# A change to a kernel

A Trainium2 kernel in raw Bass for eight cores. Each change is traced through the code before it is run; then its result is given, and at the end why.

## The inputs

From the reference program:

~~~python
kernel_name = 'mk_sandwich_d1_jaxref_1024_84814b'
def setup_inputs(seed: int = 0):
    np.random.seed(seed)
    _w = jnp.asarray
    def _L0_attn_setup():
        import jax, jax.numpy as jnp
        import numpy as np
        HIDDEN = 1024
        HEADS = 16
        HEAD_DIM = HIDDEN // HEADS
        SCALE = HEAD_DIM ** (-0.5)
        EPS = 1e-06
        key = jax.random.key(seed)
        k1, k2, k3, k4, k5 = jax.random.split(key, 5)
        B, S = (2, 2048)
        std = HIDDEN ** (-0.5)
        return {'x': jax.random.normal(k1, (B, S, HIDDEN), dtype=jnp.float32), 'Wq': jax.random.normal(k2, (HIDDEN, HIDDEN), dtype=jnp.float32) * std, 'Wk': jax.random.normal(k3, (HIDDEN, HIDDEN), dtype=jnp.float32) * std, 'Wv': jax.random.normal(k4, (HIDDEN, HIDDEN), dtype=jnp.float32) * std, 'Wo': jax.random.normal(k5, (HIDDEN, HIDDEN), dtype=jnp.float32) * std}
    _L0_attn_in = _L0_attn_setup()
    def _L0_ffn_setup():
        import jax, jax.numpy as jnp
        import numpy as np
        D_IN, D_HID = (1024, 4096)
        def _ternary(key, shape):
            return jax.random.randint(key, shape, -1, 2).astype(jnp.float32)
        def _tlin(x, w, s):
            return jnp.einsum('bsi,oi->bso', x, w) * s
        key = jax.random.key(seed)
        ks = jax.random.split(key, 12)
        inv = lambda fan: 1.0 / np.sqrt(fan).astype(np.float32)
        return {'x': jax.random.normal(ks[0], (4, 2048, D_IN), dtype=jnp.float32), 'w1_w': _ternary(ks[1], (D_HID, D_IN)), 'w1_s': jax.random.uniform(ks[2], (D_HID,), dtype=jnp.float32) * inv(D_IN), 'w2_w': _ternary(ks[3], (D_HID, D_IN)), 'w2_s': jax.random.uniform(ks[4], (D_HID,), dtype=jnp.float32) * inv(D_IN), 'h1_w': _ternary(ks[5], (D_HID, D_HID)), 'h1_s': jax.random.uniform(ks[6], (D_HID,), dtype=jnp.float32) * inv(D_HID), 'h2_w': _ternary(ks[7], (D_HID, D_HID)), 'h2_s': jax.random.uniform(ks[8], (D_HID,), dtype=jnp.float32) * inv(D_HID), 'w3_w': _ternary(ks[9], (D_IN, D_HID)), 'w3_s': jax.random.uniform(ks[10], (D_IN,), dtype=jnp.float32) * inv(D_HID)}
    _L0_ffn_in = _L0_ffn_setup()
    _d = {
        "L0_attn_x": _L0_attn_in["x"],
        "L0_attn_Wq": _L0_attn_in["Wq"],
        "L0_attn_Wk": _L0_attn_in["Wk"],
        "L0_attn_Wv": _L0_attn_in["Wv"],
        "L0_attn_Wo": _L0_attn_in["Wo"],
        "L0_ffn_w1_w": _L0_ffn_in["w1_w"],
        "L0_ffn_w1_s": _L0_ffn_in["w1_s"],
        "L0_ffn_w2_w": _L0_ffn_in["w2_w"],
        "L0_ffn_w2_s": _L0_ffn_in["w2_s"],
        "L0_ffn_h1_w": _L0_ffn_in["h1_w"],
        "L0_ffn_h1_s": _L0_ffn_in["h1_s"],
        "L0_ffn_h2_w": _L0_ffn_in["h2_w"],
        "L0_ffn_h2_s": _L0_ffn_in["h2_s"],
        "L0_ffn_w3_w": _L0_ffn_in["w3_w"],
        "L0_ffn_w3_s": _L0_ffn_in["w3_s"],
    }
    _x0 = _d["L0_attn_x"]
    _d["L0_attn_x"] = jax.random.normal(jax.random.fold_in(jax.random.key(seed), 1), (2, 8192, 1024), dtype=_x0.dtype)
    del _x0
    return _d
~~~

## The kernel

This version passes the check below. Parts that the changes do not touch are left out, as marked.

~~~python
import numpy as np
from contextlib import ExitStack
import concourse.bass as bass
import concourse.mybir as mybir
from concourse.bass_utils import run_bass_kernel_spmd
F32 = mybir.dt.float32
BF16 = mybir.dt.bfloat16
AF = mybir.ActivationFunctionType
ALU = mybir.AluOpType
D, NH, DH, NCD, DHID, NCH = 1024, 16, 64, 8, 4096, 32
S_ALL, T_OWN = 8192, 2048
QT = 512
NQT = T_OWN // QT
BLK = 512
NBLK = S_ALL // BLK
NKC = S_ALL // 128
CK = 1024
NCK = S_ALL // CK
EPS_LN = 1e-5
EPS_ATT = 1e-6
ATT_SCALE = DH ** -0.5
INV_SQRT2 = 0.7071067811865476
WO0, W12_0, H1_0, H2_0, W3_0, NWB = 0, 2, 18, 50, 82, 90
ENGS = ("pe", "act", "dve", "sy", "gp")
class Item:
    def __init__(self, cost, fn, blk=None, last=False):
        self.w, self.fn, self.blk, self.last = cost, fn, blk, last
class Builder:
    def __init__(self):
        self.nc = bass.Bass("TRN2", target_bir_lowering=False)
        self.ctx = ExitStack()
        self.streams = {e: [] for e in ENGS}
        self.sems, self.cnt = {}, {}
        self.waited = {e: {} for e in ENGS}
    def sem(self, name):
        self.sems[name] = self.ctx.enter_context(self.nc.semaphore(name))
        self.cnt[name] = 0
        return name
    def emit(self, eng, fn, waits=(), inc=None, n=1):
        need = {}
        for s, v in waits:
# ... lines 42 to 49 left out
        def closure(e, fn=fn, wl=wl, h=h, n=n):
            for hw, v in wl:
                e.wait_ge(hw, v)
            fn(e).then_inc(h, n)
        self.streams[eng].append(closure)
        return (inc, self.cnt[inc])
    def dma(self, eng, dst, src, sem, waits=()):
        return self.emit(eng, lambda e: e.dma_start(dst, src), waits, inc=sem, n=16)
    def act(self, out, in_, func, waits, **more):
        return self.emit("act", lambda e: e.activation(out, in_, func, **more), waits)
    def now(self, *engs):
        return [(s, self.cnt[s]) for s in engs if self.cnt[s] > 0]
    def put_off(self, ticks, fn):
        if ticks:
            self.steps.append((self.ticks + ticks, fn))
        else:
            fn()
    def tick(self):
        self.ticks += 1
        due = [fn for t, fn in self.steps if t <= self.ticks]
        self.steps = [(t, fn) for t, fn in self.steps if t > self.ticks]
        for fn in due:
            fn()
    def place(self, name, cols, dtype, off_kb, parts=128):
        off = int(off_kb * 1024)
        t = self.nc.alloc_sbuf_tensor_at(name, [parts, cols], dtype, offset=self.base + off)
        return t
    def tensors(self):
        nc = self.nc
        def din(n, s):
            return nc.dram_tensor(n, s, F32, kind="ExternalInput").ap()
# ... lines 81 to 88 left out
        self.out = nc.dram_tensor("out", [NQT, NCD, 128, QT], F32, kind="ExternalOutput").ap()
        self.K_sc = nc.dram_tensor("K_sc", [NCD, 128, S_ALL], BF16).ap()
        self.V_sc = nc.dram_tensor("V_sc", [NCD, 128, S_ALL], BF16).ap()
        self.Q_sc = nc.dram_tensor("Q_sc", [NQT, NCD, 128, QT], BF16).ap()
        self.y1_sc = nc.dram_tensor("y1_sc", [NQT, NCD, 128, QT], F32).ap()
        self.slab = self.ctx.enter_context(nc.sbuf_tensor("slab", [128, 207 * 1024], mybir.dt.uint8))
        self.base = nc.sbuf_base - 207 * 1024
        P = self.place
# ... lines 97 to 110 left out
        def sm(name, cols, dtype=F32):
            nonlocal small
            t = P(name, cols, dtype, small)
            small += -(-cols * (4 if dtype == F32 else 2) // 32) * 32 / 1024
            return t
        self.onesb = sm("onesb", 128, BF16)
        self.onesf = sm("onesf", 128)
        self.idt = sm("idt", 128)
# ... lines 119 to 123 left out
        self.s3b = sm("s3b", 8)
        self.epsl = sm("epsl", 8)
        self.mva = sm("mva", 2 * NKC)
        self.bns = [sm(f"bns{i}", 12) for i in range(2)]
        self.dg = [sm(f"dg{i}", 128) for i in range(2)]
        o = 43.0
        assert small <= o, small
        b = o
        self.wf = {}
        self.wbf = {n: P(n + "b", NCD * D, BF16, b + 16 * i) for i, n in enumerate(("wq", "wk", "wv"))}
        self.xTb = [P(f"xTb{i}", NCD * BLK, BF16, b + 48 + 8 * i) for i in range(2)]
        self.xrb = [P(f"xrb{i}", D, F32, b + 64 + 4 * i) for i in range(2)]
        self.kblk = [P(f"kblk{i}", NCD * BLK, BF16, b + 72 + 8 * i) for i in range(2)]
        self.vblk = [P(f"vblk{i}", NCD * BLK, BF16, b + 88 + 8 * i) for i in range(2)]
        self.oacc = P("oacc", NCD * QT, F32, b + 104)
        self.rsacc = P("rsacc", NCD // 2 * 1024, F32, b + 120)
        self.rs64 = P("rs64", NCD // 2 * QT, F32, b + 136)
        self.q0 = P("q0", NCD * QT, BF16, b + 152)
        self.qst = [P("qst0", QT, BF16, b + 160), P("qst1", QT, BF16, b + 163)]
        self.Rb = [P("Rb0", QT, F32, b + 161), P("Rb1", QT, F32, 24)]
        self.stgB = P("stgB", NCD * D, F32, b + 88)
        self.stgA = P("stgA", NCD * D, F32, b + 120)
        self.io = [P(f"io{i}", QT, F32, b + 2 * i) for i in range(4)]
        self.y1b = P("y1b", NCD * QT, BF16, b + 8)
        self.ln2 = P("ln2", NCD * QT, BF16, b + 8)
        self.wring = [P(f"wring{i}", 4096, BF16, b + 16 + 8 * i) for i in range(3)]
        self.tmp = [P(f"tmp{i}", QT, F32, b + 40 + 2 * i) for i in range(4)]
        self.asq = P("asq", NCD * 2 * QT, BF16, b + 48)
        self.y1 = P("y1", NCD * QT, F32, b + 48)
        self.kring = [P(f"kring{i}", CK, BF16, b + 64 + 2 * i) for i in range(4)]
        self.fb1 = P("fb1", NCH * QT, BF16, b + 72)
        self.fb2 = P("fb2", NCH * QT, BF16, b + 104)
        self.f = P("f", NCD * QT, BF16, b + 104)
        self.fsq = P("fsq", NCD * QT, BF16, b + 112)
        self.tmp += [P(f"tmp{i}", QT, F32, b + 136 + 2 * (i - 4)) for i in (4, 5)]
        self.y1sq = [P(f"y1sq{i}", QT, BF16, b + (140 + i if i < 4 else 156 + i)) for i in range(NCD)]
        self.vring = [P(f"vring{i}", CK, BF16, b + 144 + 2 * i) for i in range(4)]
        self.lnm = [P(f"lnm{i}", QT, F32, b + 152 + 2 * i) for i in range(2)]
        self.lnr = [P(f"lnr{i}", QT, F32, b + 156 + 2 * i) for i in range(2)]
        self.rsx = P("rsx", QT, F32, b + 154)
        self.xs = [P(f"xs{i}", QT, F32, b + (64 if i < 4 else 136) + 2 * i) for i in range(NCD)]
        self.qst8 = [P(f"qst8_{i}", QT, BF16, 12 + i) for i in range(8)]
        ps = lambda n, c: self.ctx.enter_context(nc.psum_tensor(n, [128, c], F32))
        self.psS = ps("psS", 2048)
        self.psO = ps("psO", 512)
        self.psF = [ps(f"psF{i}", 512) for i in range(3)]
    def semaphores(self):
        names = ["pe", "act", "dve", "gp", "ld_c", "ld_wf0", "ld_wf1", "ld_wf2", "ld_wf3", "ld_wv0", "ld_wv1", "ld_wv2",
                 "ld_wv3", "ld_wq0", "ld_wq1", "ld_wq2", "ld_wq3",
                 "ld_x0", "ld_x1", "ld_r0", "ld_r1", "ld_w0", "ld_w1", "ld_w2",
                 "ld_k0", "ld_k1", "ld_k2", "ld_k3", "ld_v0", "ld_v1", "ld_v2", "ld_v3", "ld_q0", "ld_q1",
                 "ld_i0", "ld_i1", "ld_i2", "ld_i3", "st_k0", "st_k1", "st_v0", "st_v1", "st_q0", "st_q1", "st_q2", "st_q3", "st_q4", "st_q5", "st_q6", "st_q7", "st_y",
                 "st_o0", "st_o1", "st_o2", "st_o3"]
        for s in names:
            self.sem(s)
    def bank(self):
        i = self.fq.pop(0)
        return i, self.f_free[i]
    def give(self, i, waits):
        self.f_free[i] = list(waits)
        self.fq.append(i)
    def tslot(self):
        i = self.tn % 6
        self.tn += 1
        return i, self.t_free[i]
    def start(self):
        E = self.emit
        self.fq, self.f_free = [0, 1, 2], [[], [], []]
        E("gp", lambda e: e.memset(self.onesb[:], 1.0))
        E("gp", lambda e: e.memset(self.onesf[:], 1.0))
        self.ones_ok = [E("gp", lambda e: e.memset(self.epsl[:], EPS_LN))]
        self.xfree = [[], []]
        self.load_x(0)
        toks = {}
        quarter = [slice(i * 2 * D, (i + 1) * 2 * D) for i in range(4)]
        toks["wk"] = [self.dma("sy", self.stgA[:, sl], self.wqkv["wk"][:, sl], f"ld_wf{i}")
                      for i, sl in enumerate(quarter)]
        self.rfree = [[], []]
        self.xr_tok = {}
        for t in range(2):
            self.load_r(t)
        toks["wv"] = [self.dma("sy", self.stgB[:, sl], self.wqkv["wv"][:, sl], f"ld_wv{i}")
                      for i, sl in enumerate(quarter)]
        for src, dst in ((self.s1, self.s1b), (self.s2, self.s2b), (self.hs1, self.hs1b),
                         (self.hs2, self.hs2b), (self.ident, self.idt)):
            self.dma("sy", dst[:], src, "ld_c")
        self.c_ok = [self.dma("sy", self.s3b[:], self.s3, "ld_c")]
        self.w_ok["wk"] = self.fold(self.stgA, self.wbf["wk"], toks["wk"], 0)
        for t in range(2):
            self.stats_tile(t)
        toks["wq"] = [self.dma("sy", self.stgA[:, sl], self.wqkv["wq"][:, sl], f"ld_wq{i}", self.w_ok["wk"])
                      for i, sl in enumerate(quarter)]
        self.load_x(1, toks["wv"][-1:])
        items = self.proj_items(0)
        for it in items[:6]:
            it.fn()
        for t in range(2, 4):
            self.stats_tile(t)
# ... lines 222 to 237 left out
        self.stats_rows(4, 8)
        for src, e_, h_ in ((self.hs1b, self.he1, self.hh1), (self.hs2b, self.he2, self.hh2)):
            E("dve", lambda e, s=src, d=e_: e.tensor_scalar_mul(d[:], s[:], INV_SQRT2), self.c_ok)
            E("dve", lambda e, s=src, d=h_: e.tensor_scalar_mul(d[:], s[:], 0.5), self.c_ok)
    def fold(self, stg, dst, toks, slot):
        o = slot * 1024
        for ic in range(NCD):
            sl = slice(ic * D, (ic + 1) * D)
            cv = self.act(dst[:, sl], stg[:, sl], AF.Copy, [toks[ic // 2]])
            for h in range(2):
                last = self.emit("pe", lambda e, ic=ic, h=h: e.matmul(
                    self.psS[:, o + h * 512:o + h * 512 + 512], self.onesb[:],
                    dst[:, ic * D + h * 512: ic * D + h * 512 + 512],
                    start=(ic == 0), stop=(ic == NCD - 1)), [cv] + self.ones_ok + self.s_free[slot])
        toks = []
        for g in range(4):
            sums = bass.AP(self.psS, o + g * 256, [[2048, 128], [0, NCD], [1, 256]])
            cols = lambda t, g=g: bass.AP(t, g * 256, [[NCD * D, 128], [D, NCD], [1, 256]])
            toks.append(self.emit("dve", lambda e, sums=sums, cols=cols: e.scalar_tensor_tensor(
                cols(dst), sums, -1.0 / D, cols(stg), ALU.mult, ALU.add), [last]))
        self.s_free[slot] = [toks[-1]]
        return toks
    def load_x(self, b, waits=()):
        p = b % 2
        src = self.xT[b if b < NBLK else b - NBLK + 2]
        self.xtok[b] = self.dma("gp", self.xTb[p][:], src, f"ld_x{p}", self.xfree[p] + list(waits))
    def load_r(self, t):
        p = t % 2
        self.xr_tok[t] = self.dma("sy", self.xrb[p][:], self.xr[t], f"ld_r{p}", self.rfree[p])
    def stats_tile(self, t):
        p = t % 2
        E = self.emit
        for h in range(2):
            E("dve", lambda e, h=h: e.bn_stats(self.bns[p][:, h * 6:h * 6 + 6],
                                               self.xrb[p][:, h * 512:h * 512 + 512]), [self.xr_tok[t]])
        self.rfree[p] = self.now("dve")
        if t + 2 < NKC:
            self.load_r(t + 2)
        self.var_ok = E("dve", lambda e: e.bn_aggr(self.mva[:, 2 * t:2 * t + 2], self.bns[p][:, 0:12]),
                        self.now("dve"))
    def stats_rows(self, t0, t1):
        var = bass.AP(self.mva, 2 * t0 + 1, [[2 * NKC, 128], [2, t1 - t0]])
        a = self.act(self.rv[:, t0:t1], var, AF.Ln, [self.var_ok] + self.ones_ok, bias=self.epsl[:, 0:1])
        a = self.act(self.rv[:, t0:t1], self.rv[:, t0:t1], AF.Exp, [a], scale=-0.5)
        d = self.emit("dve", lambda e: e.tensor_scalar_mul(self.rk[:, t0:t1], self.rv[:, t0:t1], ATT_SCALE), [a])
        for t in range(t0, t1):
            self.r_ok[t] = [a, d]
    def proj_items(self, pos):
        E = self.emit
# ... lines 287 to 290 left out
        def k_item(oc):
            bk, fw = self.bank()
            def mm(e):
                for ic in range(NCD):
                    i = e.matmul(self.psF[bk][:], self.wbf["wk"][:, ic * D + oc * 128: ic * D + oc * 128 + 128],
                                 x[:, ic * BLK:(ic + 1) * BLK], start=(ic == 0), stop=(ic == NCD - 1))
                return i
            t = E("pe", mm, [self.xtok[pos], self.w_ok["wk"][oc // 2]] + fw)
            kb = self.kblk[p][:, oc * BLK:(oc + 1) * BLK]
            if pos == 0:
                d = self.act(kb, self.psF[bk][:], AF.Copy, [t])
            else:
                d = E("dve", lambda e: e.tensor_copy(kb, self.psF[bk][:]), [t] + self.kfree[p])
            self.give(bk, [d])
            if oc == NCD - 1:
                self.k_ok[b] = [d]
                dst = bass.AP(self.K_sc.tensor, b * BLK, [[S_ALL, 128], [128 * S_ALL, NCD], [1, BLK]])
                src = bass.AP(self.kblk[p], 0, [[NCD * BLK, 128], [BLK, NCD], [1, BLK]])
                self.k_st[b] = self.dma("sy", dst, src, f"st_k{p}", [d])
        def v_item(tk, oh):
            bk, fw = self.bank()
            tg = b * 4 + tk
            def mm(e):
                for ic in range(NCD):
                    i = e.matmul(self.psF[bk][:], x[:, ic * BLK + tk * 128: ic * BLK + tk * 128 + 128],
                                 self.wbf["wv"][:, ic * D + oh * 512: ic * D + oh * 512 + 512],
                                 start=(ic == 0), stop=(ic == NCD - 1))
                return i
            t = E("pe", mm, [self.xtok[pos], self.w_ok["wv"][2 * oh + 1]] + fw)
            dst = bass.AP(self.vblk[p], (oh * 4) * BLK + tk * 128, [[NCD * BLK, 128], [BLK, 4], [1, 128]])
            src = bass.AP(self.psF[bk], 0, [[512, 128], [128, 4], [1, 128]])
            a = self.act(dst, src, AF.Copy, [t] + self.vfree[p] + self.r_ok[tg], scale=self.rv[:, tg:tg + 1])
            self.give(bk, [a])
            if (tk, oh) == (3, 1):
                self.v_ok[b] = [a]
                dst = bass.AP(self.V_sc.tensor, b * BLK, [[S_ALL, 128], [128 * S_ALL, NCD], [1, BLK]])
                src = bass.AP(self.vblk[p], 0, [[NCD * BLK, 128], [BLK, NCD], [1, BLK]])
                self.v_st[b] = self.dma("sy", dst, src, f"st_v{p}", [a])
                if b >= 2:
                    self.x_done(pos)
        Rb = self.Rb[pos % 2]
        rst = {}
        def r_diag(j):
            tg = b * 4 + j
            i = j % 2
            rst[j] = E("dve", lambda e: e.tensor_scalar_mul(self.dg[i][:], self.idt[:], self.rv[:, tg:tg + 1]),
                       self.c_ok + self.r_ok[tg] + self.dg_free[i])
        def r_mm(j, fw):
            i, bk = j % 2, rst["bk"]
            t = E("pe", lambda e: e.matmul(self.psF[bk][:, j * 128:(j + 1) * 128], self.onesf[:], self.dg[i][:],
                                           start=True, stop=True), [rst[j]] + self.ones_ok + fw)
            self.dg_free[i] = [t]
            return t
        def r_a():
            r_diag(0)
            r_diag(1)
        def r_b():
            rst["bk"], fw = self.bank()
            r_mm(0, fw)
            r_mm(1, fw)
            r_diag(2)
            r_diag(3)
        def r_c():
            r_mm(2, [])
            t = r_mm(3, [])
            a = self.act(Rb[:], self.psF[rst["bk"]][:], AF.Copy, [t] + self.rb_free[pos % 2])
            self.give(rst["bk"], [a])
            self.rb_ok[pos % 2] = [a]
        def q_item(oc):
            bk, fw = self.bank()
            def mm(e):
                for ic in range(NCD):
                    i = e.matmul(self.psF[bk][:], self.wbf["wq"][:, ic * D + oc * 128: ic * D + oc * 128 + 128],
                                 x[:, ic * BLK:(ic + 1) * BLK], start=(ic == 0), stop=(ic == NCD - 1))
                return i
            t = E("pe", mm, [self.xtok[pos], self.w_ok["wq"][oc // 2]] + fw)
            if b == 0:
                d = E("dve", lambda e: e.tensor_mul(self.q0[:, oc * QT:(oc + 1) * QT], self.psF[bk][:], Rb[:]),
                      [t] + self.rb_ok[pos % 2])
                self.q0_ok = [d]
            else:
                i = oc % 2 if pos < NBLK else oc
                dst = (self.qst if pos < NBLK else self.qst8)[i]
                d = E("dve", lambda e: e.tensor_mul(dst[:], self.psF[bk][:], Rb[:]),
                      [t] + self.rb_ok[pos % 2] + self.qst_free[i])
                self.qst_free[i] = [self.dma("sy", self.Q_sc[b, oc], dst[:], f"st_q{i}", [d])]
            self.give(bk, [d])
            self.rb_free[pos % 2] = [d]
# ... lines 379 to 381 left out
        if pos < NBLK:
            for oc in range(NCD):
                items.append(Item(8, lambda oc=oc: k_item(oc)))
            for tk in range(4):
                for oh in range(2):
# ... lines 387 to 392 left out
    def x_done(self, b):
        self.xfree[b % 2] = self.now("pe")
        if b + 2 < NBLK + 2:
            self.load_x(b + 2)
    def att_batch(self, kt, koff, k_w, vt, voff, v_w, q_ap, q_w, kcg, first, last, add, done, evac=None,
                  rs=None):
        E = self.emit
# ... lines 400 to 404 left out
            def mm(e, j=j):
                for h in range(2):
                    i = e.matmul(self.psS[:, j * 1024 + h * 512: j * 1024 + h * 512 + 512],
                                 kt[h * 64:h * 64 + 64, koff + j * 128: koff + j * 128 + 128],
                                 q_ap[h * 64:h * 64 + 64], start=True, stop=True)
                return i
# ... lines 411 to 448 left out
    def att_close(self):
        prev, self.pend = self.pend, None
        if prev is not None:
            prev()
    def adds(self, dst, fresh):
        def add(wt, sig):
            E = self.emit
            if fresh:
                return E("dve", lambda e: e.tensor_tensor(dst, wt[:, 0:1024], wt[:, 1024:2048], ALU.add),
                         [sig[1]] + self.acc_w)
            d = E("dve", lambda e: e.tensor_tensor(dst, dst, wt[:, 0:1024], ALU.add), [sig[0]] + self.now("dve"))
            return E("dve", lambda e: e.tensor_tensor(dst, dst, wt[:, 1024:2048], ALU.add), [sig[1], d])
        return add
    def normalise(self, hp, sums, s_w, o_src, o_w, more=None):
        E = self.emit
        st = {}
        def high():
            st["a"] = self.act(self.rhi[:], sums, AF.Copy, s_w + self.rh_free)
        def low():
            st["d"] = E("dve", lambda e: e.tensor_tensor(self.rlo[:], sums, self.rhi[:], ALU.subtract),
                        [st["a"]] + self.rh_free)
            self.acc_w = [st["a"], st["d"]]
        def total():
            bk, fw = self.bank()
            def mm(e):
                for h in range(2):
                    for s, r in enumerate((self.rhi, self.rlo)):
                        i = e.matmul(self.psF[bk][h * 64:h * 64 + 64, :], self.onesb[:, 0:64],
                                     r[:, h * 512:h * 512 + 512], start=(s == 0), stop=(s == 1))
                return i
# ... lines 479 to 488 left out
        def divide():
            r = E("dve", lambda e: e.reciprocal(self.rec[:], self.rec[:]), [st["r"]])
            r = E("dve", lambda e: e.tensor_mul(self.obuf[:, hp * QT:(hp + 1) * QT], o_src, self.rec[:]),
                  [r] + o_w + self.ob_free)
            self.rec_free = [r]
            self.otmp_free = [r]
            self.ob_ok = [r]
            self.n_norm += 1
        for k, fn in enumerate((high, low, total, divide)):
            self.put_off(k + 1, fn)
    def att0_block(self, b):
        E = self.emit
        p = b % 2
        end = b == NBLK - 1
# ... lines 503 to 507 left out
            def plus(s, ps, t):
                if b == 0:
                    return E("dve", lambda e: e.tensor_copy(s, ps[:]), [t] + self.acc_w)
                return E("dve", lambda e: e.tensor_tensor(s, s, ps[:], ALU.add), [t])
            def evac(t, hp=hp, dst=dst, on_pe=on_pe, o=o, plus=plus):
                if end:
                    finish(t, hp, dst, on_pe, o, plus)
                    return
                self.o_free = [plus(o, self.psO, t)]
                if on_pe:
                    self.give(self.rs_bank, [plus(dst, self.psF[self.rs_bank], t)])
                if hp == NCD - 1:
                    self.vfree[p] = [t, self.v_st[b]]
            def done(t, d, hp=hp):
                if d is not None:
                    self.rs_tok[hp] = [d]
# ... lines 524 to 526 left out
                    def mm(e):
                        for h in range(2):
                            for s, r in enumerate((self.rhi, self.rlo)):
                                i = e.matmul(self.psF[bk][h * 64:h * 64 + 64, :], self.onesb[:, 0:64],
                                             r[:, h * 512:h * 512 + 512], start=False, stop=(s == 1))
                        return i
# ... lines 533 to 562 left out
    def chunk_order(self):
        for q in range(1, NQT):
            for hp in range(NCD):
                for ck in range(NCK):
                    yield q, hp, ck
# ... lines 568 to 574 left out
        ring, src, free = ((self.kring, self.K_sc, self.kr_free) if kind == "k" else
                           (self.vring, self.V_sc, self.vr_free))
        st = self.k_st if kind == "k" else self.v_st
        b1 = (ck + 1) * CK // BLK - 1
        w = free[s] + [st[b1], st[b1 - 1]]
        self.kv_tok[kind, n] = self.dma("sy", ring[s][:], src[hp, :, ck * CK:(ck + 1) * CK], f"ld_{kind}{s}", w)
    def load_q(self, n):
        if n >= (NQT - 1) * NCD:
            return
        q, hp = 1 + n // NCD, n % NCD
        self.q_tok[n] = self.dma("sy", self.qring[n % 2][:], self.Q_sc[q, hp], f"ld_q{n % 2}",
                                 self.qr_free[n % 2] + sum(self.qst_free, []))
    def att_rest(self, n_pe):
        n = 0
        for c, (q, hp, ck) in enumerate(self.chunks):
# ... lines 590 to 592 left out
            for g in range(4):
                kc = ck * 8 + g * 2
                first, last = kc == 0, kc == NKC - 2
                on_pe, n = n < n_pe, n + 1
                def done(t, d, c=c, s=s, g=g, last=last, hp=hp, acc=acc, qn=qn, close=(n == n_pe)):
                    if close:
                        a = self.act(self.rsx[:], self.psF[self.rs_bank][:], AF.Copy, [t])
# ... lines 600 to 622 left out
    def load_w(self):
        if not self.w_order or not self.w_slots:
            return
        blk = self.w_order.pop(0)
        s = self.w_slots.pop(0)
        t = self.dma("gp", self.wring[s][:], self.wb[blk[1]], f"ld_w{s}", self.wr_free[s])
        self.w_at[blk] = (s, t)
    def w_use(self, blk):
        s, t = self.w_at[blk]
        return self.wring[s], [t]
    def w_done(self, blk):
        s, _ = self.w_at.pop(blk)
        self.wr_free[s] = self.now("pe")
        self.w_slots.append(s)
        self.load_w()
    def ln_items(self, a_of, sq_of, ready, k, lag, load):
        E = self.emit
        def sums():
            b0, w0 = self.bank()
            b1, w1 = self.bank()
            def mm(src, bk):
                def fn(e):
                    for c in range(NCD):
                        i = e.matmul(self.psF[bk][:], self.onesb[:], src(c), start=(c == 0), stop=(c == NCD - 1))
                    return i
                return fn
            t0 = E("pe", mm(a_of, b0), ready() + w0)
            t1 = E("pe", mm(sq_of, b1), ready() + w1)
            self.ln_pe = [t1]
            m, r = self.lnm[k], self.lnr[k]
            self.ln_ok[k] = None
            st = {}
            def small():
                d = E("dve", lambda e: e.tensor_scalar_mul(m[:], self.psF[b0][:], 1.0 / D), [t0] + self.mr_free[k])
                self.give(b0, [d])
                d = E("dve", lambda e: e.tensor_mul(r[:], m[:], m[:]), [d])
                d = E("dve", lambda e: e.scalar_tensor_tensor(r[:], self.psF[b1][:], 1.0 / D, r[:],
                                                              ALU.mult, ALU.subtract), [t1, d])
                self.give(b1, [d])
                st["d"] = d
            def rstd():
                a = self.act(r[:], r[:], AF.Ln, [st["d"]], bias=self.epsl[:, 0:1])
                a = self.act(r[:], r[:], AF.Exp, [a], scale=-0.5)
                self.ln_ok[k] = [a, st["d"]]
            self.put_off(lag[0], small)
            self.put_off(lag[1], rstd)
            load()
        def all_steps():
            while self.ln_ok[k] is None:
                self.tick()
        self.ln_ready[k] = all_steps
        return [Item(16, sums)]
    def chain_items(self, q):
        E = self.emit
        items = []
        A = lambda c: self.asq[:, c * 1024: c * 1024 + 512]
        SQ = lambda c: self.asq[:, c * 1024 + 512: c * 1024 + 1024]
        xt_of = {}
        end = q == NQT - 1
        lag = (1, 2) if q else (0, 0)
        xs = (lambda c: self.xs[c]) if end else (lambda c: self.io[c % 4])
        def load_all():
            for c in range(NCD):
                xt_of[c] = self.dma("sy", self.xs[c][:], self.xT[q, :, c * QT:(c + 1) * QT],
                                    f"ld_{'kv'[c // 4]}{c % 4}", self.kr_free[c % 4] + self.vr_free[c % 4])
        def load(c):
            if c < NCD and not end:
                i = c % 4
                xt_of[c] = self.dma("sy", self.io[i][:], self.xT[q, :, c * QT:(c + 1) * QT], f"ld_i{i}",
                                    self.io_free[i])
        def wo_item(oc):
            assert self.n_norm == NCD * (q + 1), (q, self.n_norm)
            blk = (q, WO0 + oc // 4)
            wt, ww = self.w_use(blk)
            bk, fw = self.bank()
            def mm(e):
                for ic in range(NCD):
                    i = e.matmul(self.psF[bk][:], wt[:, (oc % 4) * 1024 + ic * 128:(oc % 4) * 1024 + ic * 128 + 128],
                                 self.obuf[:, ic * QT:(ic + 1) * QT], start=(ic == 0), stop=(ic == NCD - 1))
                return i
            t = E("pe", mm, ww + self.ob_ok + fw)
            if oc == 0 and end:
                load_all()
            if oc % 4 == 3:
                self.w_done(blk)
            def out():
                a = self.act(A(oc), self.psF[bk][:], AF.Copy, [t] + self.asq_free)
                a = self.act(SQ(oc), self.psF[bk][:], AF.Square, [t])
                self.give(bk, [a])
                self.a_ok = [a]
# ... lines 713 to 715 left out
        for oc in range(NCD):
            items.append(Item(8, lambda oc=oc: wo_item(oc), (q, WO0 + oc // 4), oc % 4 == 3))
        items += self.ln_items(A, SQ, lambda: self.a_ok, 0, lag, lambda: [load(c) for c in range(4)])
        def y_item(c):
# ... lines 720 to 722 left out
            xt = xt_of[c]
            ts, tw = self.tslot()
            tt = self.tmp[ts]
            y = self.y1[:, c * QT:(c + 1) * QT]
            d = E("dve", lambda e: e.tensor_sub(tt[:], A(c), self.lnm[0][:]), self.ln_ok[0] + tw)
            d = E("dve", lambda e: e.tensor_mul(tt[:], tt[:], self.lnr[0][:]), [d])
            d = E("dve", lambda e: e.tensor_add(y, tt[:], xs(c)[:]), [d, xt] + self.ln_pe)
            self.t_free[ts] = [d]
            self.io_free[i] = [d]
            self.mr_free[0] = [d]
            load(c + 4)
            self.y_st = d if end else self.dma("sy", self.y1_sc[q, c], y, "st_y", [d])
            def copies():
                a = self.act(self.y1b[:, c * QT:(c + 1) * QT], y, AF.Copy, [d] + self.w12_pe)
                a = self.act(self.y1sq[c][:], y, AF.Square, [d])
                self.y_ok[c] = [a]
            if c == 0:
                self.y_ok = {}
            self.put_off(lag[1], copies)
        for c in range(NCD):
            items.append(Item(0, lambda c=c: y_item(c)))
        def all_y():
            while len(self.y_ok) < NCD:
                self.tick()
            return self.y_ok[NCD - 1]
        items += self.ln_items(lambda c: self.y1b[:, c * QT:(c + 1) * QT],
                               lambda c: self.y1sq[c][:], all_y, 0, lag, lambda: None)
        def l_item(c):
            if c == 0:
                self.ln_ready[0]()
            ts, tw = self.tslot()
            tt = self.tmp[ts]
            d = E("dve", lambda e: e.tensor_sub(tt[:], self.y1[:, c * QT:(c + 1) * QT], self.lnm[0][:]),
                  self.ln_ok[0] + tw)
            d = E("dve", lambda e: e.tensor_mul(self.ln2[:, c * QT:(c + 1) * QT], tt[:], self.lnr[0][:]),
                  [d] + self.ln_pe)
            self.t_free[ts] = [d]
            self.mr_free[0] = [d]
            self.l_ok = [d]
            self.asq_free = [d, self.y_st]
            self.y_all[q] = [self.y_st]
        for c in range(NCD):
            items.append(Item(0, lambda c=c: l_item(c)))
        return items
    def w12_items(self, q):
        E = self.emit
        def item(oc):
            blk = (q, W12_0 + oc // 2)
            wt, ww = self.w_use(blk)
            off = (oc % 2) * 2048
            bks = [self.bank(), self.bank()]
            toks = []
            for k in range(2):
                def mm(e, k=k):
                    for ic in range(NCD):
                        i = e.matmul(self.psF[bks[k][0]][:],
                                     wt[:, off + k * 1024 + ic * 128: off + k * 1024 + ic * 128 + 128],
                                     self.ln2[:, ic * QT:(ic + 1) * QT], start=(ic == 0), stop=(ic == NCD - 1))
                    return i
                toks.append(E("pe", mm, ww + self.l_ok + bks[k][1]))
            if oc % 2 == 1:
                self.w_done(blk)
            s, sw = self.tslot()
            u, uw = self.tslot()
            ba, bb = bks[0][0], bks[1][0]
            a = self.act(self.tmp[s][:], self.psF[ba][:], AF.Sigmoid, [toks[0]] + sw, scale=self.s1b[:, oc:oc + 1])
            d = E("dve", lambda e: e.scalar_tensor_tensor(self.tmp[u][:], self.psF[ba][:], self.s1b[:, oc:oc + 1],
                                                          self.tmp[s][:], ALU.mult, ALU.mult), [a] + uw)
            self.t_free[s] = [d]
            self.give(ba, [d])
            d = E("dve", lambda e: e.scalar_tensor_tensor(
                self.fb1[:, oc * QT:(oc + 1) * QT], self.psF[bb][:], self.s2b[:, oc:oc + 1], self.tmp[u][:],
                ALU.mult, ALU.mult), [toks[1], d] + self.fb1_free)
            self.t_free[u] = [d]
            self.give(bb, [d])
            self.fb1_tok[oc] = [d]
            self.w12_pe = [toks[1]]
        return [Item(6, lambda oc=oc: item(oc), (q, W12_0 + oc // 2), oc % 2 == 1) for oc in range(NCH)]
    def h_items(self, q, which):
        E = self.emit
        base, src, dst, he, hh = ((H1_0, self.fb1, self.fb2, self.he1, self.hh1) if which == 1 else
                                  (H2_0, self.fb2, self.fb1, self.he2, self.hh2))
        items = []
        st = {}
        def item(oc, part):
            blk = (q, base + oc)
            wt, ww = self.w_use(blk)
            if part == 0:
                st["bk"], st["fw"] = self.bank()
            bk = st["bk"]
            rdy = (self.fb1_tok if which == 1 else self.fb2_tok)[part * 8 + 7]
            def mm(e):
                for ic in range(part * 8, part * 8 + 8):
                    i = e.matmul(self.psF[bk][:], wt[:, ic * 128:(ic + 1) * 128], src[:, ic * QT:(ic + 1) * QT],
                                 start=(ic == 0), stop=(ic == NCH - 1))
                return i
            t = E("pe", mm, ww + rdy + (st["fw"] if part == 0 else []))
            if part < 3:
                return
            self.w_done(blk)
            hold = {}
            def erf():
                s, sw = self.tslot()
                a = self.act(self.tmp[s][:], self.psF[bk][:], AF.Erf, [t] + sw, scale=he[:, oc:oc + 1])
                hold["s"], hold["a"] = s, a
            def product():
                s, (u, uw) = hold["s"], self.tslot()
                d = E("dve", lambda e: e.scalar_tensor_tensor(self.tmp[u][:], self.tmp[s][:], 1.0, self.psF[bk][:],
                                                              ALU.add, ALU.mult), [hold["a"]] + uw)
                self.t_free[s] = [d]
                self.give(bk, [d])
                hold["u"], hold["d"] = u, d
            def scaled():
                u = hold["u"]
                w = self.fin_w if which == 1 else []
                a = self.act(dst[:, oc * QT:(oc + 1) * QT], self.tmp[u][:], AF.Copy, [hold["d"]] + w,
                             scale=hh[:, oc:oc + 1])
                self.t_free[u] = [a]
                (self.fb2_tok if which == 1 else self.fb1_tok)[oc] = [a]
            for k, fn in enumerate((erf, product, scaled)):
                self.put_off(k + 1, fn)
        for oc in range(NCH):
            for part in range(4):
                items.append(Item(8, lambda oc=oc, part=part: item(oc, part), (q, base + oc), part == 3))
        return items
    def w3_items(self, q):
        E = self.emit
        items = []
        st = {}
        def item(oc, part):
            blk = (q, W3_0 + oc)
            wt, ww = self.w_use(blk)
            if part == 0:
                st["bk"], st["fw"] = self.bank()
            bk = st["bk"]
            rdy = self.fb1_tok[part * 8 + 7]
            def mm(e):
                for ic in range(part * 8, part * 8 + 8):
                    i = e.matmul(self.psF[bk][:], wt[:, ic * 128:(ic + 1) * 128], self.fb1[:, ic * QT:(ic + 1) * QT],
                                 start=(ic == 0), stop=(ic == NCH - 1))
                return i
            t = E("pe", mm, ww + rdy + (st["fw"] if part == 0 else []))
            if part < 3:
                return
            self.w_done(blk)
            self.fb1_free = [t]
            self.f_ok = None
            def out():
                a = self.act(self.f[:, oc * QT:(oc + 1) * QT], self.psF[bk][:], AF.Copy, [t],
                             scale=self.s3b[:, oc:oc + 1])
                a = self.act(self.fsq[:, oc * QT:(oc + 1) * QT], self.psF[bk][:], AF.Square, [t],
                             scale=self.s3b[:, oc:oc + 1])
                self.give(bk, [a])
                self.f_ok = [a]
            self.put_off(1, out)
        for oc in range(NCD):
            for part in range(4):
                items.append(Item(8, lambda oc=oc, part=part: item(oc, part), (q, W3_0 + oc), part == 3))
        return items
    def final_items(self, q):
        E = self.emit
        F = lambda c: self.f[:, c * QT:(c + 1) * QT]
        yt_of = {}
        end = q == NQT - 1
        def load(c):
            if c < NCD and not end:
                yt_of[c] = self.dma("sy", self.io[c % 4][:], self.y1_sc[q, c], f"ld_i{c % 4}",
                                    self.io_free[c % 4] + self.y_all[q])
        items = self.ln_items(F, lambda c: self.fsq[:, c * QT:(c + 1) * QT], lambda: self.f_ok, 1, (0, 1),
                              lambda: [load(c) for c in range(4)])
        def item(c):
            i = c % 4
            if c == 0:
                self.ln_ready[1]()
            if c >= 2:
                load(c + 2)
            ts, tw = self.tslot()
            tt = self.tmp[ts]
            d = E("dve", lambda e: e.tensor_sub(tt[:], F(c), self.lnm[1][:]), self.ln_ok[1] + tw)
            d = E("dve", lambda e: e.tensor_mul(tt[:], tt[:], self.lnr[1][:]), [d])
            y = self.y1[:, c * QT:(c + 1) * QT] if end else self.io[i][:]
            d = E("dve", lambda e: e.tensor_add(y, tt[:], y), [d] + ([] if end else [yt_of[c]]))
            self.t_free[ts] = [d]
            self.mr_free[1] = [d]
            self.io_free[i] = [self.dma("sy", self.out[q, c], y, f"st_o{i}", [d])]
            self.fin_w = [d] + self.ln_pe
        for c in range(NCD):
            items.append(Item(0, lambda c=c: item(c)))
        return items
    def merge(self, items, att, n):
        alike = not any(i.w for i in items)
        total = len(items) if alike else sum(i.w for i in items)
        done = made = 0
        for it in items:
            it.fn()
            done += 1 if alike else it.w
            while made < n * done // total:
                next(att)
                made += 1
            self.tick()
    def build(self):
        self.tensors()
        self.semaphores()
        self.xtok, self.k_ok, self.v_ok, self.k_st, self.v_st = {}, {}, {}, {}, {}
        self.r_ok = {}
        self.pend, self.steps, self.ticks = None, [], 0
        self.ln_ready = [None, None]
        self.wn = self.tn = self.idn = self.n_norm = 0
        self.s_free, self.w_free, self.o_free = [[], []], [[], [], []], []
        self.t_free = [[] for _ in range(6)]
        self.rh_free = self.rec_free = self.otmp_free = self.ob_free = []
        self.acc_w = []
        self.kfree, self.vfree = [[], []], [[], []]
        self.rb_ok, self.rb_free = [[], []], [[], []]
        self.qst_free = [[] for _ in range(8)]
        self.rs_tok = {}
        self.dg_free = [[], []]
        self.w_ok = {}
        self.start()
        self.acc_w = self.w_ok["wv"] + self.w_ok["wq"]
        spans = {b: (2, 4 * b + 8, 4 * b + 16) for b in range(2, 14, 2)}
        spans[1] = (1, 8, 16)
        todo = []
        for b in range(1, NBLK):
            items = self.proj_items(b)
            if b in spans:
                n, t0, t1 = spans[b]
                todo = [list(range(t0, t1))[i::n] for i in range(n)]
                todo = [list(x) for x in np.array_split(np.arange(t0, t1), n)]
                rows = (t0, t1)
            if todo:
                part = todo.pop(0)
                st = [Item(0, lambda t=int(t): self.stats_tile(t)) for t in part]
                if not todo:
                    st.append(Item(0, lambda r=rows: self.stats_rows(*r)))
                out = []
                for i, it in enumerate(items):
                    out.append(it)
                    lo, hi = i * len(st) // len(items), (i + 1) * len(st) // len(items)
                    out += st[lo:hi]
                items = out
            if b == NBLK - 1:
                kept = [self.proj_items(NBLK), self.proj_items(NBLK + 1)]
                for i, its in enumerate(kept):
                    for j in range(3):
                        items.insert(3 + 6 * i + 2 * j, its[j])
            self.merge(items, self.att0_block(b - 1), 16)
            if b == 14:
                self.chunks = list(self.chunk_order())
                self.kvn, self.kv_tok, self.q_tok = {"k": 0, "v": 0}, {}, {}
                self.kr_free = [self.rfree[0] + self.rfree[1] for _ in range(4)]
                self.vr_free = [list(self.w_ok["wq"]) for _ in range(4)]
                self.qr_free = [[], []]
                for _ in range(4):
                    self.load_kv("k")
                    self.load_kv("v")
                self.load_q(0)
                self.load_q(1)
        pd = self.now("pe")
        self.wr_free = [list(pd) for _ in range(3)]
        self.w_slots, self.w_at = [0, 1, 2], {}
        chain = [self.chain_items(q) for q in range(NQT)]
        last = [self.final_items(q) for q in range(NQT)]
        spans = []
        cur = []
        for q in range(NQT):
            cur += self.mix(self.w12_items(q), last[q - 1] if q else [], 2) + self.h_items(q, 1)
            h2, w3 = self.h_items(q, 2), self.w3_items(q)
            if q == NQT - 1:
                cur += h2 + w3 + last[q]
                break
            wo, ln_a, ys, ln_b, ls = self.parts(chain[q + 1])
            cur += h2[:92]
            spans.append(cur)
            for it in h2[100:] + w3[:24]:
                it.w = 3
            cur = h2[92:100] + wo[:4] + h2[100:104] + wo[4:] + h2[104:112] + ln_a
            cur += self.mix(h2[112:], ys, 2) + w3[:3] + ln_b + self.mix(w3[3:22], ls, 2) + w3[22:]
        spans.append(cur)
        order = []
        for it in chain[0] + sum(spans, []):
            if it.blk is not None and it.blk not in order:
                order.append(it.blk)
        self.w_order = order
        for _ in range(3):
            self.load_w()
        self.merge(kept[0][3:] + kept[1][3:], self.att0_block(NBLK - 1), 16)
        n_pe = 22
        att = self.att_rest(n_pe)
        for _ in range(2):
            next(att)
        p0 = self.now("pe", "act", "dve") + [self.k_st[NBLK - 1], self.k_st[NBLK - 2],
                                             self.v_st[NBLK - 1], self.v_st[NBLK - 2]] + sum(self.qst_free, [])
        self.asq_free = list(p0)
        self.t_free = [list(p0) for _ in range(6)]
        self.io_free = [list(p0) for _ in range(4)]
        self.mr_free = [list(p0), list(p0)]
        self.fb1_free, self.fin_w, self.w12_pe = list(p0), list(p0), list(p0)
        self.ln_ok = [[], []]
        self.y_all, self.fb1_tok, self.fb2_tok = {}, {}, {}
        self.acc_w = list(p0)
        wo, ln_a, ys, ln_b, ls = self.parts(chain[0])
        for part, n in ((wo, 4), (ln_a, 3), (ys, 5), (ln_b, 3), (ls, 5)):
            self.merge(part, att, n)
        per = NKC // 2 * NCD
        for i, part in enumerate(spans):
            self.merge(part, att, per - n_pe if i == 0 else per if i < 3 else 0)
            if i < 3:
                self.put_off(1, self.att_close)
        assert not self.steps
        self.fin = [(s, self.cnt[s]) for s in self.cnt if self.cnt[s] > 0]
    def parts(self, chain):
        return chain[:8], chain[8:9], chain[9:17], chain[17:18], chain[18:]
    def mix(self, main, side, lead):
        out = list(main[:lead])
        n, k = len(main) - lead, 0
        for i, it in enumerate(main[lead:]):
            out.append(it)
            while k < len(side) * (i + 1) // n:
                out.append(side[k])
                k += 1
        return out
    def realize(self):
        fin = [(self.sems[s], v) for s, v in self.fin]
        with self.nc.Block() as blk:
            @blk.tensor
            def _(t):
                for fn in self.streams["pe"]:
                    fn(t)
            @blk.scalar
            def _(s):
                for fn in self.streams["act"]:
                    fn(s)
            @blk.vector
            def _(v):
                for fn in self.streams["dve"]:
                    fn(v)
            @blk.sync
            def _(sy):
                for fn in self.streams["sy"]:
                    fn(sy)
                for h, v in fin:
                    sy.wait_ge(h, v)
            @blk.gpsimd
            def _(g):
                for fn in self.streams["gp"]:
                    fn(g)
        self.ctx.close()
        return self.nc
def build():
    b = Builder()
    b.build()
    return b.realize()
def lay_weights(inputs):
    f32 = lambda n: np.asarray(inputs[n], np.float32)
    def proj(W):
        return np.ascontiguousarray(W.T.reshape(NCD, 128, D).transpose(1, 0, 2).reshape(128, NCD * D))
    def blocks(W, nic, noc):
        return W.T.reshape(nic, 128, noc, 128).transpose(2, 1, 0, 3).reshape(noc, 128, nic * 128)
    wo = blocks(f32("L0_attn_Wo"), NCD, NCD)
    w1 = blocks(f32("L0_ffn_w1_w"), NCD, NCH)
    w2 = blocks(f32("L0_ffn_w2_w"), NCD, NCH)
    wb = np.empty((NWB, 128, 4096), np.float32)
    for g in range(2):
        wb[WO0 + g] = wo[4 * g:4 * g + 4].transpose(1, 0, 2).reshape(128, 4096)
    for g in range(16):
        wb[W12_0 + g] = np.stack([w1[2 * g], w2[2 * g], w1[2 * g + 1], w2[2 * g + 1]], 1).reshape(128, 4096)
    wb[H1_0:H1_0 + 32] = blocks(f32("L0_ffn_h1_w"), NCH, NCH)
    wb[H2_0:H2_0 + 32] = blocks(f32("L0_ffn_h2_w"), NCH, NCH)
# ... lines 1092 to 1112 left out
def kernel(**inputs):
    nc = build()
    maps = lay_inputs(inputs)
    res = run_bass_kernel_spmd(nc, maps, core_ids=list(range(8)))
    out = np.empty((2, S_ALL, D), np.float32)
    for c in range(8):
        b, q = c // 4, c % 4
        o = np.asarray(res.results[c]["out"], np.float32)
        out[b, q * T_OWN:(q + 1) * T_OWN] = o.transpose(0, 3, 1, 2).reshape(T_OWN, D)
    return out
~~~

## The check

Each version is built for the chip and then run in the instruction-level simulator with its race detector on. The run must end, and the outputs must be finite and agree with the reference within bounds. A version can fail by a data race, a semaphore race, a deadlock, NaN or inf, wrong values, a read of memory that it has not written, or a refusal by the build. The simulator fills memory that was never written with NaN and refuses most reads of bytes that still belong to an earlier tile.

## Change 1, to the kernel above

~~~diff
--- before.py
+++ after.py
@@ -173,7 +173,7 @@
                  "ld_x0", "ld_x1", "ld_r0", "ld_r1", "ld_w0", "ld_w1", "ld_w2",
                  "ld_k0", "ld_k1", "ld_k2", "ld_k3", "ld_v0", "ld_v1", "ld_v2", "ld_v3", "ld_q0", "ld_q1",
                  "ld_i0", "ld_i1", "ld_i2", "ld_i3", "st_k0", "st_k1", "st_v0", "st_v1", "st_q0", "st_q1", "st_q2", "st_q3", "st_q4", "st_q5", "st_q6", "st_q7", "st_y",
-                 "st_o0", "st_o1", "st_o2", "st_o3"]
+                 "st_o0", "st_o1", "st_o2", "st_o3", "st_e0", "st_e1", "st_e2", "st_e3", "st_e4", "st_e5"]
         for s in names:
             self.sem(s)
     def bank(self):
@@ -867,13 +867,15 @@
             self.w_done(blk)
             self.fb1_free = [t]
             self.f_ok = None
+            if oc == 0:
+                self.f_tok = {}
             def out():
                 a = self.act(self.f[:, oc * QT:(oc + 1) * QT], self.psF[bk][:], AF.Copy, [t],
                              scale=self.s3b[:, oc:oc + 1])
                 a = self.act(self.fsq[:, oc * QT:(oc + 1) * QT], self.psF[bk][:], AF.Square, [t],
                              scale=self.s3b[:, oc:oc + 1])
                 self.give(bk, [a])
-                self.f_ok = [a]
+                self.f_ok = self.f_tok[oc] = [a]
             self.put_off(1, out)
         for oc in range(NCD):
             for part in range(4):
@@ -909,6 +911,43 @@
         for c in range(NCD):
             items.append(Item(0, lambda c=c: item(c)))
         return items
+    def end_items(self, q):
+        E = self.emit
+        F = lambda c: self.f[:, c * QT:(c + 1) * QT]
+        Y = lambda c: self.y1[:, c * QT:(c + 1) * QT]
+        st = {}
+        def sums(c):
+            if c == 0:
+                st["b0"], w0 = self.bank()
+                st["b1"], w1 = self.bank()
+            else:
+                w0 = w1 = []
+            while c not in self.f_tok:
+                self.tick()
+            for b, src, w in ((st["b0"], self.f, w0), (st["b1"], self.fsq, w1)):
+                t = E("pe", lambda e, b=b, src=src: e.matmul(
+                    self.psF[b][:], self.onesb[:], src[:, c * QT:(c + 1) * QT], start=(c == 0), stop=(c == NCD - 1)),
+                    self.f_tok[c] + w)
+            st["t"] = t
+        def rest():
+            sums(NCD - 1)
+            m, r, mr = self.lnm[1], self.lnr[1], self.lnm[0]
+            b0, b1, t = self.psF[st["b0"]], self.psF[st["b1"]], st["t"]
+            self.act(self.bns[0][:, 0:1], self.epsl[:, 0:1], AF.Ln, self.now("dve"))
+            a = self.act(r[:], b0[:], AF.Square, [t] + self.mr_free[1], scale=1.0 / D)
+            d = E("dve", lambda e: e.scalar_tensor_tensor(r[:], b1[:], 1.0 / D, r[:], ALU.mult, ALU.subtract), [t, a])
+            d0 = E("dve", lambda e: e.tensor_scalar_mul(m[:], b0[:], 1.0 / D), [t, a] + self.mr_free[1])
+            a = self.act(r[:], r[:], AF.Ln, [d], bias=self.epsl[:, 0:1])
+            a = self.act(r[:], r[:], AF.Exp, [a], scale=-0.5)
+            d = E("dve", lambda e: e.tensor_mul(mr[:], m[:], r[:]), [a, d0] + self.mr_free[0])
+            for c in range(NCD):
+                g = E("gp", lambda e, c=c: e.tensor_tensor(Y(c), Y(c), mr[:], ALU.subtract), [d] + self.y_all[q])
+                ts, tw = self.tslot()
+                tt = self.tmp[ts]
+                v = E("dve", lambda e, c=c, tt=tt: e.tensor_mul(tt[:], F(c), r[:]), [a] + tw)
+                o = E("dve", lambda e, c=c, tt=tt: e.tensor_add(tt[:], tt[:], Y(c)), [v, g])
+                self.t_free[ts] = [self.dma("sy", self.out[q, c], tt[:], f"st_e{ts}", [o])]
+        return [Item(0, lambda c=c: sums(c)) for c in range(NCD - 1)] + [Item(0, rest)]
     def merge(self, items, att, n):
         alike = not any(i.w for i in items)
         total = len(items) if alike else sum(i.w for i in items)
@@ -989,7 +1028,11 @@
             cur += self.mix(self.w12_items(q), last[q - 1] if q else [], 2) + self.h_items(q, 1)
             h2, w3 = self.h_items(q, 2), self.w3_items(q)
             if q == NQT - 1:
-                cur += h2 + w3 + last[q]
+                end = self.end_items(q)
+                cur += h2 + w3[:7]
+                for c in range(NCD - 1):
+                    cur += [end[c]] + w3[7 + 4 * c:11 + 4 * c]
+                cur += [end[-1]]
                 break
             wo, ln_a, ys, ln_b, ls = self.parts(chain[q + 1])
             cur += h2[:92]
~~~

### Trace

1. The diff, hunk by hunk.
 - Semaphore list: adds `st_e0`..`st_e5`.
 - `w3_items`: adds the dictionary `f_tok`, cleared at `oc == 0`, part 3, and filled by `out` beside `f_ok`.
 - New `end_items(q)`: uses two psF banks, `f`, `fsq`, `lnm[0]`, `lnm[1]`, `lnr[1]`, `bns[0]`, `y1`, the six `tmp` slots and `out[q, c]`, with `st_e{ts}`.
 - `build`: for `q == NQT - 1`, `last[q]` gives way to end items interleaved with `w3`.

2. Semaphores. The old list counts 55 names (5 general, 12 weight-stage, 7 x/r/w, 10 k/v/q, 4 io, 12 k/v/q stores, 1 y, 4 out). Six more make 61, and the Trainium skill's overview page gives 256 per core. `tslot` returns `tn % 6`, so `ts` is 0..5 and every `st_e{ts}` exists. `self.fin` takes every semaphore with a count above 0, so the final output stores are waited for on sync.

3. Slicing. `w3` has 32 items. `w3[:7]` comes first, then for c = 0..6 `end[c]` and `w3[7+4c:11+4c]`: 7..10, 11..14, ..., 27..30, and for c = 6 `w3[31:35]`, which is item 31 alone. All 32 appear once and in order, so the weight-block order and its `w_done` calls are unchanged. `end` has 7 sums plus `rest`; `end[-1]` is `rest`, and it calls `sums(7)`.

4. Is `f_tok[c]` present when `sums(c)` runs? Part 3 of oc is item 4·oc+3, and its `put_off(1, out)` falls due at the tick following that same item. For c = 0, item 3 lies in `w3[:7]`. For c = 1, item 7 opens the slice before `end[1]`. For c = 6, item 27 is in 27..30. For c = 7, item 31 precedes `rest`. Each key is present, so `while c not in self.f_tok: self.tick()` never spins. The dictionary is cleared at item 3 of q = 3, before its `out`, so no token from q = 2 survives. For q < 3 `f_ok` receives the same list as before.

5. Can `bank()` pop an empty list? There are three banks. The last h2 group gives its bank in `product`, two ticks after its part 3, thus after `w3[0]`. `w3[3]` gives oc 0's bank in its tick. `w3[4]` takes one for oc 1, leaving two, and `sums(0)` pops both. At item 7 `out` for oc 1 gives its bank back in the tick, and item 8 takes it for oc 2. The middle trip is alike: item 15 gives, item 16 takes. The last is item 27 giving and item 28 taking. The final attention normalisation, started by `put_off(1, self.att_close)`, belongs to the start of this span, before the `wo` items that assert `n_norm`; part of `total` is left out, but `wo`, w12 and h1 pop banks after it. No pop meets an empty list.

6. Accumulation. Banks b0 and b1 are held from c = 0 to c = 7, with `start=(c == 0)` and `stop=(c == NCD - 1)`. Interleaved w3 groups use the third bank only. The Trainium skill's PSUM page says a first matmul clears bits across its own 2 KiB bank; each `psF` tensor is 512 fp32, one whole bank, and psS (4), psO (1) and psF (3) fill eight. Neither open group can be cleared by w3. The first pair waits `w0` and `w1`; later matmuls wait `f_tok[c]`, the `fsq` token, which follows the `f` write on ScalarE's FIFO.

7. PSUM readers in `rest`. `t` is the last matmul on b1; the one on b0 precedes it on TensorE, whose matmuls complete in order. ScalarE's `Square` reads b0 after `t`. VectorE reads b1 with `[t, a]`, then b0 for `m`, also with `[t, a]`, so ScalarE has finished with b0. No two engines meet in one bank. Each VectorE instruction has at most one PSUM input: b1 with SBUF `r`, then b0 alone.

8. Arithmetic. `Square` with `scale=1.0 / D` gives mean²; the next line gives sum(f²)/D − mean². Ln with `bias=epsl` and Exp with −0.5 give rstd. `mr` = mean·rstd, Y becomes y − mr, and the output is f·rstd + y − mr, equal to (f − mean)·rstd + y. The variance comes from the same `f` and `fsq` sums as before.

9. The extra `Ln` into `bns[0][:, 0:1]`. Is that memory in use? `bns` was touched by `bn_stats` and `bn_aggr` on VectorE, and the wait is `self.now("dve")`, covering both. It reads `epsl`, memset at start and already waited for by ScalarE in `stats_rows` through `ones_ok`. Ln(1e-5) is finite, and no one reads the result. Its wait names only work emitted earlier.

10. `lnm` and `lnr` reuse. `r` and `m` (index 1) were last read by `final_items(2)`; both writers wait `mr_free[1]`, that item's final VectorE add. `mr` is `lnm[0]`, last read by the `l_item` of q = 3; the write waits `mr_free[0]` on the same engine. `m` is ordered by `d0`, `r` by `a`. Their places, b+152 to b+160, lie apart from tmp 4 and 5 at b+136 to b+140.

11. Could GpSimd overwrite Y while another engine still reads it? Earlier readers are the ScalarE `copies` and the VectorE `tensor_sub` in `l_item`. The subtract waits `d`, a VectorE token after all those subs on a FIFO engine; `d` waits `a`, a ScalarE token later than the copies. So both reader sets are complete. The writer is `y_all[3]`, holding `y_st`, the VectorE token of `y_item` 7, set by the `l_item`s of this chain. Operands are SBUF fp32, legal for GpSimd, which cannot touch PSUM. Partitions match element by element, so each Q7 core uses only its own. Weight DMAs ahead on that queue depend only on earlier PE work.

12. The tmp loop. For c = 0 VectorE writes `tt` after `[a] + tw`, where `tw` covers the last h2 reader on ScalarE or VectorE; `f` precedes `a` on ScalarE. The add waits `[v, g]`, and the store waits `[o]`. `g` has its own token per chunk, 4..11 if the three memsets counted 1..3. For c = 6 and 7 the slots of c = 0 and 1 return: `tw` is `st_e{ts}` at 16, the full count, before the second store can be issued and take it to 32. One DMA is in flight per semaphore. Shapes are [128, 512] fp32 on both sides.

13. Lost waits. Dropping `last[3]` removes its `io_free`, `fin_w` and `st_o` updates, but nothing later uses them. Its constructor still sets `ln_ready[1]`, which merely reads `self.ln_ok[1]` as before. `rest` puts nothing off, so `assert not self.steps` holds. With n = 0 in this merge, attention is not advanced. Every wait names a token already emitted, so streams cannot form a cycle. The hidden part of `emit` is not relied on beyond its visible interface.

14. Forecast: no fault was found. The riskiest access is the in-place GpSimd write of `y1`; `[d] + self.y_all[q]` closes it, since `d` itself follows the ScalarE token `a`. The two long-held banks are the next risk, closed by the count in step 5. A pass is expected.

Verdict before the run: it passes the check (chance of passing: 90 in 100).

### Result

The version passed the check. It also gave the right result on a Trainium2 chip.

## Why change 1 passed

A near version failed with a data race:

~~~text
PsumBankConflict: PSUM bank conflict (core 0): DVE READ(psF0) and the earlier Activation READ(psF0) both use PSUM bank 5, partitions 0-31, and nothing orders them: the earlier instruction is Activation instruction #3139 and engine DVE is only synchronized with Activation instructions through #3137.
Prior Instruction I-33675 : ACT Activation out=[dt.float32@lnr1_136_set:[[512, 128], [1, 512]]] in=[dt.float32@psF0_set:[[512, 128], [1, 512]], 0, 0.0009765625, 0] func=ActivationFunctionType.Square  update:S[act]++1
[cut]
~~~

From that version to this one:

~~~diff
--- before.py
+++ after.py
@@ -936,6 +936,6 @@
             self.act(self.bns[0][:, 0:1], self.epsl[:, 0:1], AF.Ln, self.now("dve"))
             a = self.act(r[:], b0[:], AF.Square, [t] + self.mr_free[1], scale=1.0 / D)
-            d0 = E("dve", lambda e: e.tensor_scalar_mul(m[:], b0[:], 1.0 / D), [t] + self.mr_free[1])
             d = E("dve", lambda e: e.scalar_tensor_tensor(r[:], b1[:], 1.0 / D, r[:], ALU.mult, ALU.subtract), [t, a])
+            d0 = E("dve", lambda e: e.tensor_scalar_mul(m[:], b0[:], 1.0 / D), [t, a] + self.mr_free[1])
             a = self.act(r[:], r[:], AF.Ln, [d], bias=self.epsl[:, 0:1])
             a = self.act(r[:], r[:], AF.Exp, [a], scale=-0.5)
~~~

The easiest place to break is in `rest`, where ScalarE and VectorE both read bank b0. ScalarE runs `AF.Square` on `b0`, and VectorE scales the same `b0` into `m`.

Token `t` orders both reads after the matmuls, but it does not order them against each other. Two things do that here. The line for `d` comes first on the VectorE queue and waits `[t, a]`. The line for `d0` also waits `[t, a] + self.mr_free[1]`. So `Square` is complete before VectorE opens b0.

In the near version `d0` stood ahead of `d` and waited only `[t] + self.mr_free[1]`. Its message names exactly this pair: an Activation `Square` read of psF0 with scale 0.0009765625 (1/1024), and a DVE read, in bank 5. DVE was synchronized with Activation only through #3137, while the `Square` is #3139.

The rule is in the message and on the Trainium skill's PSUM page: two engines may not access one bank and quadrant at once, and read against read counts. That page reports error 1004 and mostly wrong data for such reads on trn2. The near version on a chip is not run.

The in-place GpSimd write to `Y(c)` holds too: `d` follows the VectorE readers and, through `a`, the ScalarE `copies`.

The trace in hindsight. Step 7 decided it: it put `Square` and the `m` read in the same bank and closed them with `[t, a]`. Step 14 instead ranked the GpSimd write of `y1` as riskiest; the near run shows the b0 read pair was a real hazard.

Step 13 is false in one phrase: `ln_ready[1]` "merely reads `self.ln_ok[1]`". It is `all_steps`, which also calls `self.tick()` while that entry is `None`. The verdict is unaffected.

The other counts hold: 55 and 61 semaphores, eight banks, 32 `w3` items.

Step 5 partly rests on left-out lines of `att_rest` and `total`, and step 12's `gp` count on left-out `start` lines; the result exposes no fault there.

To carry over. When a change splits the reads of one matmul's result in a PSUM bank between ScalarE and VectorE, check that the later reader is ordered after the earlier reader's token, directly or through other instructions that waited on it, and not only after that matmul.
